# Attention and feed-forward block with a top-2 mixture of eight experts

A Trainium2 kernel in raw Bass, and a series of changes to it. Each change is traced through the code, then its result is given.

The mixer phase loops over eight batches with `nc.Fori`. In each trip five engine programs run two attention layers, a feed-forward part and the routing, ordered by semaphores that, `scattered` apart, `nc.all_engine_barrier` clears at the end of the trip. Routing gives each chosen token a slot `expert * CAP + rank`, and Pool scatters the token's row to that row of `xs`. The expert phase builds a table of 30 steps of 384 rows, loads each step's rows and weights, and stores the results in `eo`. The combine phase gathers two rows of `eo` per token by slot and adds them, weighted, to the stored residual.

## The inputs

The reference program's inputs, by name, type and shape:

~~~text
x: float32 [8, 512, 256]
ctx_1024: float32 [8, 512, 256]
mask_Bx1x1xS2_ff0: float32 [8, 1, 1, 512]
g_xattn: float32 [1]
g_ffn: float32 [1]
L0_xattn_cq_w: float32 [256, 256]
L0_xattn_cq_b: float32 [256]
L0_xattn_ck_w: float32 [256, 256]
L0_xattn_ck_b: float32 [256]
L0_xattn_cv_w: float32 [256, 256]
L0_xattn_cv_b: float32 [256]
L0_xattn_co_w: float32 [256, 256]
L0_xattn_co_b: float32 [256]
L0_xattn_co_g: float32 [256]
L0_xattn_co_be: float32 [256]
L0_xattn_sq_w: float32 [256, 256]
L0_xattn_sq_b: float32 [256]
L0_xattn_sk_w: float32 [256, 256]
L0_xattn_sk_b: float32 [256]
L0_xattn_sv_w: float32 [256, 256]
L0_xattn_sv_b: float32 [256]
L0_xattn_so_w: float32 [256, 256]
L0_xattn_so_b: float32 [256]
L0_xattn_so_g: float32 [256]
L0_xattn_so_be: float32 [256]
L0_xattn_fi_w: float32 [256, 1024]
L0_xattn_fi_b: float32 [1024]
L0_xattn_fo_w: float32 [1024, 256]
L0_xattn_fo_b: float32 [256]
L0_xattn_fo_g: float32 [256]
L0_xattn_fo_be: float32 [256]
L0_ffn_rms_weight: float32 [256]
L0_ffn_gate_w: float32 [8, 256]
L0_ffn_w1: float32 [8, 896, 256]
L0_ffn_w2: float32 [8, 256, 896]
L0_ffn_w3: float32 [8, 896, 256]
~~~

## The kernel

This version passes the check below. Parts that the changes do not touch are left out, as marked.

~~~python
import concourse.bass as bass
from concourse import mybir
from contextlib import ExitStack
F32 = mybir.dt.float32
F32R = mybir.dt.float32r
BF16 = mybir.dt.bfloat16
U32 = mybir.dt.uint32
I32 = mybir.dt.int32
ALU = mybir.AluOpType
ACT = mybir.ActivationFunctionType
AX = mybir.AxisListType
P = 128
B, S, D = 8, 512, 256
H, DH = 16, 16
F = 1024
I = 896
NE = 8
QT = S // P
KD = D // P
KF = F // P
NP_ = H // 2
G = 4
NG = H // G
HALF = P // 2
SCALE = 1.0 / 4.0
LN_EPS = 1e-5
RMS_EPS = 1e-6
KI = I // P
GT = 3
GR = GT * P
T = B * S
STEPS = (2 * T + NE * (GR - 1)) // GR
STEPS += STEPS % 2
CAP = T + GR
ROW_MASK, ROW_MAX = 3 * DH, 3 * DH + 2
def split_products(hi_l, lo_l, hi_r, lo_r):
    return [(hi_l, hi_r), (hi_l, lo_r), (lo_l, hi_r)]
def mixer_phase(nc, ctx, A, scratch):
    sb = lambda name, shape, dt=F32: ctx.enter_context(nc.sbuf_tensor(name, shape, dt))
    sem_list = []
    def sem(name):
        s = ctx.enter_context(nc.semaphore(name))
        sem_list.append(s)
        return s
    ident, topv, slots, tanh_g = A["ident"], A["topv"], A["slots"], A["tanh_g"]
    experts, running = A["experts"], A["running"]
    w_hi = sb("w_hi", [P, 8, KD, D], F32R)
    w_lo = sb("w_lo", [P, 8, KD, D], F32R)
    fi_hi = sb("fi_hi", [P, KD, F], F32R)
    fi_lo = sb("fi_lo", [P, KD, F], F32R)
    fo_hi = sb("fo_hi", [P, KF, D], F32R)
    fo_lo = sb("fo_lo", [P, KF, D], F32R)
    gate_hi = sb("gate_hi", [P, KD, NE], F32R)
    gate_lo = sb("gate_lo", [P, KD, NE], F32R)
    rows = {n: sb("row_" + n, [P, D]) for n in ROW_NAMES}
    cols = sb("cols", [P, 4 * KD + KF])
    neg_half = sb("neg_half", [P, QT])
    Q, K, V, O = 0, 1, 2, 3
    first_row = sb("first_row", [P, NE])
    before = sb("before", [P, P], BF16)
    ones_sq = sb("ones_sq", [P, P], BF16)
    col_of = lambda l, which, mt: cols[:, 4 * l + 2 * which + mt:4 * l + 2 * which + mt + 1]
    fi_col = lambda mt: cols[:, 4 * KD + mt:4 * KD + mt + 1]
    with nc.sbuf_tensor("w_raw", [P, 8, KD, D], F32) as w_raw, \
            nc.sbuf_tensor("fi_raw", [P, KD, F], F32) as fi_raw, \
            nc.sbuf_tensor("fo_raw", [P, KF, D], F32) as fo_raw, \
            nc.sbuf_tensor("gate_raw", [P, KD, NE], F32) as gate_raw, \
            nc.sbuf_tensor("g_raw", [P, 2], F32) as g_raw, \
            nc.semaphore("weights_in") as weights_in, \
            nc.semaphore("hi_made") as hi_made, \
            nc.semaphore("lo_made") as lo_made, \
            nc.semaphore("ident_zero") as ident_zero, \
            nc.semaphore("ident_made") as ident_made, \
            nc.semaphore("iota_made") as iota_made, \
            nc.semaphore("tanh_made") as tanh_made, \
# ... lines 76 to 81 left out
        def _(sp):
            sp.dma_start(w_raw[:, :, :, :], A["attn_w"]).then_inc(weights_in, 16)
            sp.dma_start(fi_raw[:, :, :], A["fi_w"]).then_inc(weights_in, 16)
            sp.dma_start(fo_raw[:, :, :], A["fo_w"]).then_inc(weights_in, 16)
            sp.dma_start(gate_raw[:, :, :], A["gate_w"]).then_inc(weights_in, 16)
            sp.dma_start(cols[:, :], A["cols"]).then_inc(weights_in, 16)
            for n in ROW_NAMES:
                sp.dma_start(rows[n][:, :], A[n].partition_broadcast(P)).then_inc(weights_in, 16)
            sp.dma_start(g_raw[:, 0:1], A["g_xattn"].partition_broadcast(P)).then_inc(weights_in, 16)
            sp.dma_start(g_raw[:, 1:2], A["g_ffn"].partition_broadcast(P)).then_inc(weights_in, 16)
        n_loads = 5 + len(ROW_NAMES) + 2
        @block.scalar
        def _(act):
            act.wait_ge(weights_in, 16 * n_loads)
            act.activation(tanh_g[:, :], g_raw[:, :], ACT.Tanh).then_inc(tanh_made, 1)
        @block.vector
        def _(dve):
            dve.memset(running[:, :, :], 0.0)
            dve.memset(neg_half[:, :], -0.5).then_inc(hi_made, 1)
            dve.wait_ge(weights_in, 16 * n_loads)
            for n, (raw, hi, lo) in enumerate(raws):
                dve.tensor_copy(hi, raw).then_inc(hi_made, 1)
            for n, (raw, hi, lo) in enumerate(raws):
                dve.wait_ge(hi_made, n + 2)
                dve.tensor_tensor(lo, raw, hi.bitcast(F32), ALU.subtract).then_inc(lo_made, 1)
        @block.gpsimd
        def _(pool):
            pool.memset(ident[:, :], 0.0).then_inc(ident_zero, 1)
            pool.wait_ge(ident_zero, 1)
            pool.affine_select(out=ident[:, :], in_=ident[:, :], compare_op=ALU.not_equal, fill=1.0,
                               base=0, pattern=[[-1, P]], channel_multiplier=1).then_inc(ident_made, 1)
            pool.memset(ones_sq[:, :], 1.0).then_inc(ident_zero, 1)
            pool.memset(before[:, :], 1.0).then_inc(ident_zero, 1)
            pool.wait_ge(ident_zero, 3)
            pool.affine_select(out=before[:, :], in_=before[:, :], compare_op=ALU.is_gt, fill=0.0,
                               base=0, pattern=[[1, P]], channel_multiplier=-1)
            pool.iota(experts[:, :], pattern=[[1, NE]], base=0, channel_multiplier=0,
                      allow_small_or_imprecise_dtypes=True).then_inc(iota_made, 1)
            pool.wait_ge(iota_made, 1)
            pool.tensor_scalar(first_row[:, :], experts[:, :], float(CAP), 0.0, ALU.mult, ALU.add)
# ... lines 122 to 135 left out
    vaug = sb("vaug", [P, QT, H, 2 * DH])
    probs = sb("probs", [P, 4, 2, S])
    ev = sb("ev", [P, NG, S])
    nmf = ev[0:G, NG - 1]
    negmax = sb("negmax", [P, NG, QT, G])
    nm_hi = sb("nm_hi", [G, S], F32R)
    nm_lo = sb("nm_lo", [G, S], F32R)
    words = lambda ap: ap.bitcast(F32)
    mask_row, mask_hi, mask_lo = ev[0:1, NG - 1], nm_hi[0:1, :], nm_lo[0:1, :]
    ones_row = kz[ROW_MAX:ROW_MAX + 1, 0, 0, :]
    zero_row = kz[HALF:HALF + 1, 0, 0, :]
    stats = sb("stats", [P, QT, 6])
    mv = sb("mv", [P, QT, 2])
    var_eps = sb("var_eps", [P, QT])
    rstd = sb("rstd", [P, QT])
    sumsq = sb("sumsq", [P, QT])
    rden = sb("rden", [P, QT, H])
    logits = sb("logits", [P, QT, NE])
    max8 = sb("max8", [P, QT, 8])
    idx8 = sb("idx8", [P, QT, 8], U32)
    chosen_f = sb("chosen_f", [P, QT, 2])
    onehot = sb("onehot", [P, 2, QT, NE])
    picks = sb("picks", [P, QT, NE], BF16)
    place = sb("place", [P, QT, NE])
    weighed = sb("weighed", [P, 2, QT, NE])
    slot_f = sb("slot_f", [P, 2 * QT])
    slot_now = sb("slot_now", [P, 2 * QT], U32)
    ps = ctx.enter_context(nc.psum_tensor("ps", [P, 8, S], F32))
    ones_r = nm_hi[0:1, :]
    with nc.semaphore("cleared") as cleared, nc.semaphore("ones_placed") as ones_placed, \
            nc.Block() as block:
        @block.vector
        def _(dve):
            dve.memset(kz[:, :, :, :].bitcast(F32), 0.0).then_inc(cleared, 1)
            dve.memset(work[:, :].bitcast(F32), 0.0).then_inc(cleared, 1)
            dve.memset(vaug[:, :, :, :], 0.0).then_inc(cleared, 1)
            dve.memset(ones_r.bitcast(F32), 1.0).then_inc(cleared, 1)
            dve.wait_ge(cleared, 3)
            dve.memset(vaug[:, :, :, DH:DH + 1], 1.0)
        @block.sync
        def _(sp):
            sp.wait_ge(cleared, 4)
            for half in range(2):
                for t in range(2):
                    sp.dma_start(words(kz[HALF * half + ROW_MAX + t:HALF * half + ROW_MAX + t + 1, :, half, :]),
                                 words(ones_r).unsqueeze(1).to_broadcast([1, NP_, S])).then_inc(ones_placed, 16)
            sp.wait_ge(ones_placed, 64)
    scattered = ctx.enter_context(nc.semaphore("scattered"))
    x_in = sem("x_in")
    ctx_in = sem("ctx_in")
    mask_in = sem("mask_in")
    mask_made = sem("mask_made")
    var_made = sem("var_made")
    rstd_made = sem("rstd_made")
    normed = sem("normed")
    affine_mul = sem("affine_mul")
    res_made = sem("res_made")
# ... lines 193 to 222 left out
    in_hi_made = sem("in_hi_made")
    in_lo_made = sem("in_lo_made")
    sq_made = sem("sq_made")
    out_made = sem("out_made")
    stored = sem("stored")
    lg_mm = sem("lg_mm")
    picks_made = sem("picks_made")
    rank_mm = sem("rank_mm")
    slots_made = sem("slots_made")
    dve_chain = sem("dve_chain")
    pool_chain = sem("pool_chain")
    N_FILL = 3 * H
    N_NM = 2 * G * 16
    scope = {}
    with nc.Fori(0, B) as b:
        with nc.Block() as block:
            @block.sync
            def _(sp):
                sp.dma_start(h_tok[:, :, :], A["ctx"][b]).then_inc(ctx_in, 16)
                sp.dma_start(x_tok[:, :, :], A["x"][b]).then_inc(x_in, 16)
                sp.dma_start(mask_row, A["mask"][b]).then_inc(mask_in, 16)
                for l in range(2):
                    if l == 0:
                        sp.wait_ge(mask_made, 3)
                    else:
                        sp.wait_ge(exp_made, 32)
                    for half in range(2):
                        for t in range(2):
                            src = ((mask_hi, mask_lo)[t] if l == 0 else zero_row)
                            sp.dma_start(words(kz[HALF * half + ROW_MASK + t:HALF * half + ROW_MASK + t + 1, :, half, :]),
                                         words(src).unsqueeze(1).to_broadcast([1, NP_, S])).then_inc(k_filled, 16)
                        for t in range(4):
                            src = ones_row if t < 2 else zero_row
                            sp.dma_start(words(qst[HALF * half + ROW_MASK + t:HALF * half + ROW_MASK + t + 1, :, :]),
                                         words(src).unsqueeze(1).to_broadcast([1, NP_, S])).then_inc(q_filled, 16)
                    for what in range(2):
                        for mt in range(KD):
                            n = 4 * l + 2 * what + mt + 1
                            sp.wait_ge(qk_hi_made, n)
                            sp.wait_ge(qk_lo_made, n)
                            parts = ((k_hi, k_lo, k_hi), (q_hi, q_hi, q_lo))[what]
                            for i in range(H // KD):
                                pair, half = (H // KD * mt + i) // 2, i % 2
                                for t in range(3):
                                    at = slice(HALF * half + DH * t, HALF * half + DH * t + DH)
                                    dst = qst[at, pair, :] if what else kz[at, pair, half, :]
                                    sp.dma_start(words(dst), words(parts[t][DH * i:DH * i + DH, mt])) \
                                        .then_inc((k_filled, q_filled)[what], 16)
                    for g in range(NG):
                        sp.wait_ge(nm_lo_made, NG * l + g + 1)
                        for j in range(G):
                            for t in range(2):
                                at = HALF * (j % 2) + ROW_MAX + t
                                sp.dma_start(words(qst[at:at + 1, 2 * g + j // 2, :]),
                                             words((nm_hi, nm_lo)[t][j:j + 1, :])) \
                                    .then_inc(nm_filled, 16)
                sp.wait_ge(out_made, QT)
                sp.dma_start(scratch["res"][b], x_tok[:, :, :]).then_inc(stored, 16)
                sp.wait_ge(stored, 16)
            @block.gpsimd
            def _(pool):
                chain = [0]
                def link(ins):
                    chain[0] += 1
                    ins.then_inc(pool_chain, 1)
                    pool.wait_ge(pool_chain, chain[0])
                def root(n):
                    pool.wait_ge(var_made, n + 1)
                    pool.tensor_tensor(rstd[:, :], var_eps[:, :], neg_half[:, :], ALU.pow) \
                        .then_inc(rstd_made, 1)
# ... lines 293 to 332 left out
                root(5)
                pool.wait_ge(slots_made, 1)
                for s in range(2):
                    for qt in range(QT):
                        n = QT * s + qt
                        pool.indirect_dma_start(
                            out=scratch["xs"], in_=n_tok[:, qt], in_offset=None,
                            out_offset=bass.IndirectOffsetOnAxis(ap=slot_now[:, n:n + 1], axis=0)) \
                            .then_inc(scattered, 16)
                pool.wait_ge(scattered, b * (16 * 2 * QT) + 16 * 2 * QT)
            @block.scalar
            def _(act):
                def hi_of_ctx(n, bank):
                    for mt in range(KD):
                        act.wait_ge(tr_ctx, KD * n + mt + 1)
                        act.activation(c_hi[:, mt], ps[:, bank + mt], ACT.Copy).then_inc(c_hi_made, 1)
                def hi_of_in(n, bank):
                    for mt in range(KD):
                        act.wait_ge(tr_in, KD * n + mt + 1)
                        act.activation(a_hi[:, mt], ps[:, bank + mt], ACT.Copy).then_inc(a_hi_made, 1)
# ... lines 353 to 403 left out
            def _(dve):
                chain = [0]
                def link(ins):
                    chain[0] += 1
                    ins.then_inc(dve_chain, 1)
                    return chain[0]
                def settle():
                    dve.wait_ge(dve_chain, chain[0])
# ... lines 412 to 435 left out
                def close(n, gamma):
                    for qt in range(QT):
                        dve.wait_ge(o_mm, QT * n + qt + 1)
                        dve.wait_ge(res_made, QT * n + qt + 1)
                        dve.tensor_tensor(h_tok[:, qt], ps[:, o_bank(n, qt), 0:D], n_tok[:, qt],
                                          ALU.add).then_inc(h_made, 1)
                    dve.wait_ge(h_made, QT * (n + 1))
                    statistics(h_tok)
# ... lines 444 to 446 left out
                    for qt in range(QT):
                        dve.tensor_tensor(h_tok[:, qt], h_tok[:, qt], rows[gamma][:, :],
                                          ALU.mult).then_inc(affine_mul, 1)
                dve.wait_ge(x_in, 16)
                statistics(x_tok)
# ... lines 452 to 455 left out
                for l in range(2):
                    if l == 1:
                        lo_of_in(1, 6)
                    for what in range(2):
                        for mt in range(KD):
                            n = 4 * l + 2 * what + mt
                            dve.wait_ge(qk_hi_made, n + 1)
                            dve.scalar_tensor_tensor(
                                (k_lo, q_lo)[what][:, mt], ps[:, (2, 0)[what] + mt],
                                col_of(l, what, mt), (k_hi, q_hi)[what][:, mt].bitcast(F32),
                                ALU.add, ALU.subtract).then_inc(qk_lo_made, 1)
                    for kt in range(QT):
                        dve.wait_ge(v_mm, QT * l + kt + 1)
                        half = kt % 2
                        dve.tensor_tensor(
                            vaug[:, kt, :, 0:DH],
                            ps[:, V_BANK[kt], 0:D].rearrange("p (h d) -> p h d", d=DH),
                            rows[("cv_b", "sv_b")[l]][:, :].rearrange("p (h d) -> p h d", d=DH),
                            ALU.add).then_inc(v_made, 1)
                    for n in range(16 * NG):
                        i = 16 * NG * l + n
# ... lines 477 to 480 left out
                    for qt in range(QT):
# ... lines 482 to 485 left out
                        dve.tensor_tensor(h_tok[:, qt].rearrange("p (h d) -> p h d", d=DH),
                                          src[:, :, 0:DH],
                                          rden[:, qt].unsqueeze(2).to_broadcast([P, H, DH]),
                                          ALU.mult).then_inc(at_norm, 1)
                    lo_of_ctx(1 + l, 4)
                    close(l, ("co_g", "so_g")[l])
# ... lines 492 to 505 left out
                for qt in range(QT):
                    dve.scalar_tensor_tensor(x_tok[:, qt], h_tok[:, qt], tanh_g[:, 1:2],
                                             x_tok[:, qt], ALU.mult, ALU.add).then_inc(out_made, 1)
                dve.wait_ge(sq_made, QT)
                dve.tensor_scalar(var_eps[:, :], sumsq[:, :], 1.0 / D, RMS_EPS, ALU.mult,
                                  ALU.add).then_inc(var_made, 1)
                dve.wait_ge(rstd_made, 6)
                for qt in range(QT):
                    dve.scalar_tensor_tensor(n_tok[:, qt], h_tok[:, qt], rstd[:, qt:qt + 1],
                                             rows["rms"][:, :], ALU.mult, ALU.mult) \
                        .then_inc(normed, 1)
                lo_of_in(3, 2)
                dve.wait_ge(lg_mm, 1)
                link(dve.tensor_copy(logits[:, :, :],
                                     ps[:, 4, 0:QT * NE].rearrange("p (q e) -> p q e", q=QT)))
                settle()
                for qt in range(QT):
                    link(dve.max(max8[:, qt], logits[:, qt]))
                settle()
                for qt in range(QT):
                    link(dve.max_index(idx8[:, qt], max8[:, qt], logits[:, qt]))
                settle()
                link(dve.tensor_copy(topv[:, bass.ds(b * QT, QT), :], max8[:, :, 0:2]))
                link(dve.tensor_copy(chosen_f[:, :, :], idx8[:, :, 0:2]))
                link(dve.tensor_copy(running[:, 0], running[:, QT]))
                settle()
                for s in range(2):
                    link(dve.tensor_tensor(
                        onehot[:, s], experts[:, :].unsqueeze(1).to_broadcast([P, QT, NE]),
                        chosen_f[:, :, s].unsqueeze(2).to_broadcast([P, QT, NE]), ALU.is_equal))
                settle()
                dve.tensor_tensor(picks[:, :, :], onehot[:, 0], onehot[:, 1], ALU.add) \
                    .then_inc(picks_made, 1)
                dve.wait_ge(rank_mm, 1)
                for qt in range(QT):
                    link(dve.tensor_tensor(running[:, qt + 1], ps[:, 5, (QT + qt) * NE:(QT + qt + 1) * NE],
                                           running[:, qt], ALU.add))
                    settle()
                link(dve.tensor_tensor(place[:, :, :],
                                       ps[:, 5, 0:QT * NE].rearrange("p (q e) -> p q e", q=QT),
                                       running[:, 0:QT], ALU.add))
                settle()
                link(dve.tensor_tensor(place[:, :, :], place[:, :, :],
                                       first_row[:, :].unsqueeze(1).to_broadcast([P, QT, NE]),
                                       ALU.add))
                settle()
                for s in range(2):
                    link(dve.tensor_tensor(weighed[:, s], onehot[:, s], place[:, :, :], ALU.mult))
                settle()
                link(dve.tensor_reduce(slot_f[:, :], weighed[:, :, :, :].rearrange("p s q e -> p (s q) e"),
                                       AX.X, ALU.add))
                settle()
                link(dve.tensor_copy(slots[:, bass.ds(b * 2 * QT, 2 * QT)], slot_f[:, :]))
                dve.tensor_copy(slot_now[:, :], slot_f[:, :]).then_inc(slots_made, 1)
                settle()
            @block.tensor
            def _(pe):
                def turn(src, bank, ready, base, done):
                    for mt in range(KD):
                        for qt in range(QT):
                            if mt == 0:
                                pe.wait_ge(ready, base + qt + 1)
                            ins = pe.transpose(ps[:, bank + mt, qt * P:(qt + 1) * P],
# ... lines 569 to 703 left out
                pe.wait_ge(picks_made, 1)
                flat = picks[:, :, :].rearrange("p q e -> p (q e)")
                pe.matmul(ps[:, 5, 0:QT * NE], before[:, :], flat, start=True, stop=True)
                pe.matmul(ps[:, 5, QT * NE:2 * QT * NE], ones_sq[:, :], flat, start=True, stop=True) \
                    .then_inc(rank_mm, 1)
        nc.all_engine_barrier(sems_to_clear=range(sem_list[0].num, sem_list[-1].num + 1))
ROW_NAMES = ["cv_b", "co_b", "co_g", "co_be", "sv_b", "so_b", "so_g", "so_be", "fo_b", "fo_g",
             "fo_be", "rms"]
V_BANK = (4, 5, 6, 7)
def o_bank(n, qt):
    return qt if n < 2 else (6, 7, 0, 1)[qt]
def expert_phase(nc, ctx, A, scratch):
    sb = lambda name, shape, dt=F32: ctx.enter_context(nc.sbuf_tensor(name, shape, dt))
    sem = lambda name: ctx.enter_context(nc.semaphore(name))
    ident, experts, running = A["ident"], A["experts"], A["running"]
    table = sb("table", [P, 3, STEPS], I32)
    counts_i = sb("counts_i", [P, NE], I32)
    zeros = sb("zeros", [P, GT, D])
    ps = ctx.enter_context(nc.psum_tensor("ps_e", [P, 8, 512], F32))
    with nc.sbuf_tensor("steps_f", [P, STEPS], F32) as steps_f, \
            nc.sbuf_tensor("firsts", [P, NE], F32) as firsts, \
            nc.sbuf_tensor("need", [P, NE], F32) as need, \
            nc.sbuf_tensor("upto", [P, 4, NE], F32) as upto, \
            nc.sbuf_tensor("past", [P, NE, STEPS], F32) as past, \
            nc.sbuf_tensor("found", [P, 6, STEPS], F32) as found, \
            nc.semaphore("iota_s") as iota_s, nc.semaphore("chain") as chain_sem, \
            nc.semaphore("counts_made") as counts_made, nc.semaphore("padded") as padded, \
            nc.Block() as block:
        @block.gpsimd
        def _(pool):
            pool.iota(steps_f[:, :], pattern=[[1, STEPS]], base=0, channel_multiplier=0,
                      allow_small_or_imprecise_dtypes=True).then_inc(iota_s, 1)
        @block.vector
        def _(dve):
            n = [0]
            def step(ins):
                n[0] += 1
                ins.then_inc(chain_sem, 1)
                dve.wait_ge(chain_sem, n[0])
            count = running[:, QT]
            step(dve.tensor_copy(counts_i[:, :], count))
            dve.memset(zeros[:, :, :], 0.0).then_inc(counts_made, 1)
            dve.wait_ge(iota_s, 1)
            over = past[:, :, 0:T // GR + 1]
            j = steps_f[:, 0:T // GR + 1]
            step(dve.tensor_scalar(found[:, 0, 0:T // GR + 1], j, float(GR), None, ALU.mult))
            step(dve.tensor_tensor(over, count.unsqueeze(2).to_broadcast([P, NE, T // GR + 1]),
                                   found[:, 0, 0:T // GR + 1].unsqueeze(1)
                                   .to_broadcast([P, NE, T // GR + 1]), ALU.is_gt))
            step(dve.tensor_reduce(need[:, :], over, AX.X, ALU.add))
            step(dve.tensor_copy(upto[:, 0], need[:, :]))
            for r, reach in enumerate((1, 2, 4)):
                step(dve.tensor_copy(upto[:, r + 1, 0:reach], upto[:, r, 0:reach]))
                step(dve.tensor_tensor(upto[:, r + 1, reach:], upto[:, r, reach:],
                                       upto[:, r, 0:NE - reach], ALU.add))
            step(dve.tensor_tensor(past[:, :, :],
                                   steps_f[:, :].unsqueeze(1).to_broadcast([P, NE, STEPS]),
                                   upto[:, 3].unsqueeze(2).to_broadcast([P, NE, STEPS]), ALU.is_ge))
            by_step = past[:, :, :].rearrange("p e n -> p n e")
            expert, begun, spare, inside, row = (found[:, m] for m in range(5))
            step(dve.tensor_reduce(expert, by_step, AX.X, ALU.add))
            step(dve.tensor_scalar(spare, expert, float(NE), None, ALU.is_ge))
            step(dve.tensor_scalar(expert, expert, float(NE - 1), None, ALU.min))
            step(dve.tensor_tensor(past[:, :, :], past[:, :, :],
                                   need[:, :].unsqueeze(2).to_broadcast([P, NE, STEPS]), ALU.mult))
            step(dve.tensor_reduce(begun, by_step, AX.X, ALU.add))
            step(dve.tensor_tensor(inside, steps_f[:, :], begun, ALU.subtract))
            step(dve.tensor_scalar(found[:, 5], spare, -1.0, 1.0, ALU.mult, ALU.add))
            step(dve.tensor_tensor(inside, inside, found[:, 5], ALU.mult))
            step(dve.tensor_scalar(inside, inside, float(GR), None, ALU.mult))
            step(dve.scalar_tensor_tensor(row, expert, float(CAP), inside, ALU.mult, ALU.add))
            step(dve.tensor_copy(table[:, 0], expert))
            step(dve.tensor_copy(table[:, 1], row))
            step(dve.tensor_tensor(row, row, found[:, 5], ALU.mult))
            step(dve.tensor_scalar(inside, steps_f[:, :], float(GR), float(NE * CAP), ALU.mult, ALU.add))
            step(dve.tensor_tensor(inside, inside, spare, ALU.mult))
            step(dve.tensor_tensor(table[:, 2], row, inside, ALU.add))
        @block.sync
        def _(sp):
            sp.wait_ge(counts_made, 1)
            for e in range(NE):
                at = sp.value_load(counts_i[0:1, e:e + 1], min_val=0, max_val=T)
                sp.dma_start(scratch["xs"][bass.ds(at + e * CAP, GR), :]
                             .rearrange("(t p) d -> p t d", p=P), zeros[:, :, :]).then_inc(padded, 16)
            sp.wait_ge(padded, 16 * NE)
    w_raw = sb("we_raw", [P, 3, KD * I])
    w_hi = sb("we_hi", [P, 2, 3, KD * I], F32R)
    w_lo = sb("we_lo", [P, 2, 3, KD * I], F32R)
    x_raw = sb("x_raw", [P, 2, GT, D])
    x_hi = sb("x_hi", [P, 2, KD, GR], F32R)
    x_lo = sb("x_lo", [P, 2, KD, GR], F32R)
    silu = sb("silu", [P, 2, GR])
    u_f = sb("u_f", [P, 2, GR])
    u_hi = sb("u_hi", [P, KI, GR], F32R)
    u_lo = sb("u_lo", [P, KI, GR], F32R)
    eo = sb("eo_sb", [P, GT, D])
    raw_in = [sem(f"raw_in{c}") for c in range(3)]
# ... lines 801 to 813 left out
    eo_out = sem("eo_out")
    def wait(eng, s, value):
        if not isinstance(value, int) or value > 0:
            eng.wait_ge(s, value)
# ... lines 818 to 825 left out
    with nc.Block() as block:
        @block.sync
        def _(sp):
            def body(i, k, last):
                n = i * 2 + k
                e = sp.value_load(table[0:1, 0, bass.ds(n, 1)], min_val=0, max_val=NE - 1)
                r = sp.value_load(table[0:1, 1, bass.ds(n, 1)], min_val=0, max_val=NE * CAP - GR)
                wait(sp, xt_mm, n * 2 - 2)
                sp.dma_start(x_raw[:, k], scratch["xs"][bass.ds(r, GR), :]
                             .rearrange("(t p) d -> p t d", p=P)).then_inc(x_in[k], 16)
                for c in range(3):
                    wait(sp, wlo_made, n * 3 - 2 + c)
                    sp.dma_start(w_raw[:, c], A["experts_w"][bass.ds(e, 1), c]
                                 .rearrange("o p n -> (o p) n")).then_inc(raw_in[c], 16)
            over_steps(sp, body)
        @block.vector
        def _(dve):
            def split(n, k, c):
                wait(dve, raw_in[c], n * 16 + 16)
                if c == 2:
                    wait(dve, down_kt, n * KI - KI)
                dve.tensor_copy(w_hi[:, k, c], w_raw[:, c]).then_inc(whi_made, 1)
                wait(dve, whi_made, n * 3 + c + 1)
                dve.tensor_tensor(w_lo[:, k, c], w_raw[:, c], w_hi[:, k, c].bitcast(F32),
                                  ALU.subtract).then_inc(wlo_made, 1)
            def lo_of_x(n, k, mt):
                wait(dve, xhi_made, n * 2 + mt + 1)
                dve.tensor_tensor(x_lo[:, k, mt], ps[:, 7, 0:GR], x_hi[:, k, mt].bitcast(F32),
                                  ALU.subtract).then_inc(xlo_made, 1)
            lo_of_x(0, 0, 0)
            lo_of_x(0, 0, 1)
            for c in range(3):
                split(0, 0, c)
            def body(i, k, last):
                n = i * 2 + k
                for it in range(KI):
                    slot = (k + it) % 2
                    wait(dve, silu_made, n * KI + it + 1)
                    wait(dve, up_mm, n * (2 * KI) + 2 * it + 2)
                    wait(dve, ulo_made, n * KI + it - 1)
                    dve.tensor_tensor(u_f[:, slot], ps[:, 2 * slot + 1, 0:GR], silu[:, slot],
                                      ALU.mult).then_inc(u_made, 1)
                    if last:
                        continue
                    if it % 2 and it < 6:
                        split(n + 1, 1 - k, it // 2)
                    if it in (3, 5):
                        lo_of_x(n + 1, 1 - k, (it - 3) // 2)
            over_steps(dve, body)
        @block.gpsimd
        def _(pool):
            def body(i, k, last):
                n = i * 2 + k
                for it in range(KI):
                    slot = (k + it) % 2
                    wait(pool, uhi_made, n * KI + it + 1)
                    pool.tensor_tensor(u_lo[:, it], u_f[:, slot], u_hi[:, it].bitcast(F32),
                                       ALU.subtract).then_inc(ulo_made, 1)
            over_steps(pool, body)
        @block.scalar
        def _(act):
            def hi_of_x(n, k, mt):
                wait(act, xt_mm, n * 2 + mt + 1)
                act.activation(x_hi[:, k, mt], ps[:, 7, 0:GR], ACT.Copy).then_inc(xhi_made, 1)
            def hi_of_u(n, k, it):
                wait(act, u_made, n * KI + it + 1)
                wait(act, down_kt, n * KI + it + 1 - KI)
                act.activation(u_hi[:, it], u_f[:, (k + it) % 2], ACT.Copy).then_inc(uhi_made, 1)
            def put_out(n):
                wait(act, down_kt, n * KI + KI)
                wait(act, eo_out, n * 16)
                act.activation(eo[:, :, :], ps[:, 4:4 + GT, 0:D], ACT.Copy).then_inc(eo_made, 1)
                r = act.value_load(table[0:1, 2, bass.ds(n, 1)], min_val=0,
                                   max_val=NE * CAP + (STEPS - 1) * GR)
                wait(act, eo_made, n * 1 + 1)
                act.dma_start(scratch["eo"][bass.ds(r, GR), :].rearrange("(t p) d -> p t d", p=P),
                              eo[:, :, :]).then_inc(eo_out, 16)
            hi_of_x(0, 0, 0)
            hi_of_x(0, 0, 1)
            def body(i, k, last):
                n = i * 2 + k
                for it in range(KI):
                    slot = (k + it) % 2
                    wait(act, up_mm, n * (2 * KI) + 2 * it + 1)
                    wait(act, u_made, n * KI + it - 1)
                    act.activation(silu[:, slot], ps[:, 2 * slot, 0:GR], ACT.Silu) \
                        .then_inc(silu_made, 1)
                    if it:
                        hi_of_u(n, k, it - 1)
                    if it == 1 and not (isinstance(n, int) and n == 0):
                        put_out(n - 1)
                    if it in (3, 5) and not last:
                        hi_of_x(n + 1, 1 - k, (it - 3) // 2)
                hi_of_u(n, k, KI - 1)
            over_steps(act, body)
            put_out(STEPS - 1)
            act.wait_ge(eo_out, 16 * STEPS)
        @block.tensor
        def _(pe):
            def turn_rows(i, n, k, mt):
                if mt == 0:
                    wait(pe, x_in[k], i * 16 + 16)
                wait(pe, xlo_made, n * 2 + mt)
                for t in range(GT):
                    ins = pe.transpose(ps[:, 7, t * P:(t + 1) * P],
                                       x_raw[:, k, t, mt * P:(mt + 1) * P], ident[:, :])
                ins.then_inc(xt_mm, 1)
            def up(n, k, it):
                slot = (k + it) % 2
                wait(pe, u_made, n * KI + it - 1)
                for c in range(2):
                    if it == 0:
                        wait(pe, wlo_made, n * 3 + c + 1)
                    cut = lambda part, kt: part[:, k, c, kt * I + it * P:kt * I + (it + 1) * P]
                    terms = [t for kt in range(KD)
                             for t in split_products(cut(w_hi, kt), cut(w_lo, kt),
                                                     x_hi[:, k, kt], x_lo[:, k, kt])]
                    for m, (left, right) in enumerate(terms):
                        ins = pe.matmul(ps[:, 2 * slot + c, 0:GR], left, right, start=m == 0,
                                        stop=m == len(terms) - 1)
                    ins.then_inc(up_mm, 1)
            def down(n, k, it):
                if it == 0:
                    wait(pe, wlo_made, n * 3 + 3)
                    wait(pe, eo_made, n)
                wait(pe, ulo_made, n * KI + it + 1)
                w2 = slice(it * D, (it + 1) * D)
                for t in range(GT):
                    rows = slice(t * P, (t + 1) * P)
                    terms = split_products(u_hi[:, it, rows], u_lo[:, it, rows],
                                           w_hi[:, k, 2, w2], w_lo[:, k, 2, w2])
                    for m, (left, right) in enumerate(terms):
                        ins = pe.matmul(ps[:, 4 + t, 0:D], left, right, start=it == 0 and m == 0,
                                        stop=it == KI - 1 and m == len(terms) - 1)
                ins.then_inc(down_kt, 1)
            turn_rows(0, 0, 0, 0)
            turn_rows(0, 0, 0, 1)
            def body(i, k, last):
                n = i * 2 + k
                wait(pe, xlo_made, n * 2 + 2)
                for it in range(KI):
                    up(n, k, it)
                    if it >= 2:
                        down(n, k, it - 2)
                    if it in (2, 4) and not last:
                        turn_rows(i + k, n + 1, 1 - k, (it - 2) // 2)
                down(n, k, KI - 2)
                down(n, k, KI - 1)
            over_steps(pe, body)
def combine_phase(nc, ctx, A, scratch, out):
    sb = lambda name, shape, dt=F32: ctx.enter_context(nc.sbuf_tensor(name, shape, dt))
    sem = lambda name: ctx.enter_context(nc.semaphore(name))
    topv, slots, tanh_g = A["topv"], A["slots"], A["tanh_g"]
    share = sb("share", [P, 4, B * QT])
    tmp = sb("share_tmp", [P, 2, B * QT])
    picked = sb("picked", [P, 2, 2, QT, D])
    res = sb("res_sb", [P, 2, QT, D])
    picked_in = [sem("picked_in0"), sem("picked_in1")]
    res_in = [sem("res_in0"), sem("res_in1")]
    gap_made, exp_made, share_made, sum_made, out_sent = (
        sem(n) for n in ("gap_made", "share_exp", "share_made", "sum_made", "out_sent"))
    with nc.Block() as block:
        @block.sync
        def _(sp):
            for b in range(B):
                if b >= 2:
                    sp.wait_ge(out_sent, 16 * (b - 1))
                sp.dma_start(res[:, b % 2], scratch["res"][b]).then_inc(res_in[b % 2], 16)
                if b:
                    sp.wait_ge(sum_made, 2 * QT * b)
                    sp.dma_start(out[b - 1], res[:, (b - 1) % 2]).then_inc(out_sent, 16)
            sp.wait_ge(sum_made, 2 * QT * B)
            sp.dma_start(out[B - 1], res[:, (B - 1) % 2]).then_inc(out_sent, 16)
            sp.wait_ge(out_sent, 16 * B)
        @block.gpsimd
        def _(pool):
            for b in range(B):
                if b >= 2:
                    pool.wait_ge(sum_made, 2 * QT * (b - 1))
                for m in range(2 * QT):
                    n = 2 * QT * b + m
                    pool.indirect_dma_start(
                        out=picked[:, b % 2, m // QT, m % QT], out_offset=None, in_=scratch["eo"],
                        in_offset=bass.IndirectOffsetOnAxis(ap=slots[:, n:n + 1], axis=0)) \
                        .then_inc(picked_in[b % 2], 16)
        @block.scalar
        def _(act):
            act.wait_ge(gap_made, 1)
            act.activation(tmp[:, 1], tmp[:, 0], ACT.Exp).then_inc(exp_made, 1)
        @block.vector
        def _(dve):
            dve.tensor_tensor(tmp[:, 0], topv[:, :, 1], topv[:, :, 0], ALU.subtract) \
                .then_inc(gap_made, 1)
            dve.wait_ge(exp_made, 1)
            dve.tensor_scalar(share[:, 0], tmp[:, 1], 1.0, None, ALU.add).then_inc(share_made, 1)
            dve.wait_ge(share_made, 1)
            dve.reciprocal(share[:, 1], share[:, 0]).then_inc(share_made, 1)
            dve.wait_ge(share_made, 2)
            dve.tensor_scalar(share[:, 2], share[:, 1], tanh_g[:, 1:2], None, ALU.mult) \
                .then_inc(share_made, 1)
            dve.wait_ge(share_made, 3)
            dve.tensor_tensor(share[:, 3], share[:, 2], tmp[:, 1], ALU.mult).then_inc(share_made, 1)
            dve.wait_ge(share_made, 4)
            for b in range(B):
                k = b % 2
                dve.wait_ge(res_in[k], 16 * (b // 2 + 1))
                dve.wait_ge(picked_in[k], 16 * 2 * QT * (b // 2 + 1))
                for s in range(2):
                    if s:
                        dve.wait_ge(sum_made, QT * (2 * b + 1))
                    for qt in range(QT):
                        n = QT * b + qt
                        dve.scalar_tensor_tensor(res[:, k, qt], picked[:, k, s, qt],
                                                 share[:, 2 + s, n:n + 1], res[:, k, qt],
                                                 ALU.mult, ALU.add).then_inc(sum_made, 1)
def build(nc, A, out):
    with ExitStack() as ctx:
        sb = lambda name, shape, dt=F32: ctx.enter_context(nc.sbuf_tensor(name, shape, dt))
        A["ident"] = sb("ident", [P, P])
        A["tanh_g"] = sb("tanh_g", [P, 2])
        A["topv"] = sb("topv", [P, B * QT, 2])
        A["slots"] = sb("slots", [P, B * 2 * QT], U32)
        A["experts"] = sb("experts", [P, NE])
        A["running"] = sb("running", [P, QT + 1, NE])
        xs = nc.dram_tensor("xs", [NE * CAP, D], F32).ap()
        eo = nc.dram_tensor("eo", [NE * CAP + STEPS * GR, D], F32).ap()
        res = nc.dram_tensor("res", [B, P, QT, D], F32).ap()
        scratch = {"xs": xs, "eo": eo, "res": res}
        with ExitStack() as phase:
            mixer_phase(nc, phase, A, scratch)
        with ExitStack() as phase:
            expert_phase(nc, phase, A, scratch)
        with ExitStack() as phase:
            combine_phase(nc, phase, A, scratch, out)
def kernel(**inputs):
    import numpy as np
# ... lines 1062 to 1065 left out
    def give(name, a):
        a = np.ascontiguousarray(a)
        arrays["in_" + name] = a
        A[name] = nc.dram_tensor("in_" + name, a.shape, mybir.dt.from_np(a.dtype),
                                 kind="ExternalInput").ap()
    def stack(w):
        return w.reshape(-1, P, w.shape[1]).transpose(1, 0, 2)
    X = {k[len("L0_xattn_"):]: np.asarray(v) for k, v in inputs.items() if k.startswith("L0_xattn_")}
# ... lines 1074 to 1092 left out
    out = nc.dram_tensor("out", [B, P, QT, D], F32, kind="ExternalOutput").ap()
# ... lines 1094 to 1097 left out
~~~

## The check

Each version is built for the chip and then run in the instruction-level simulator with its race detector on. The run must end, and the outputs must be finite and agree with the reference within bounds. A version can fail by a data race (a PSUM bank conflict among them), a semaphore race, a deadlock, NaN or inf, wrong values, a read of memory that it has not written, or a refusal by the build. The simulator fills memory that was never written with NaN and refuses most reads of bytes that still belong to an earlier tile.

## Change 1, to the kernel above

~~~diff
--- before.py
+++ after.py
@@ -180,7 +180,6 @@
                     sp.dma_start(words(kz[HALF * half + ROW_MAX + t:HALF * half + ROW_MAX + t + 1, :, half, :]),
                                  words(ones_r).unsqueeze(1).to_broadcast([1, NP_, S])).then_inc(ones_placed, 16)
             sp.wait_ge(ones_placed, 64)
-    scattered = ctx.enter_context(nc.semaphore("scattered"))
     x_in = sem("x_in")
     ctx_in = sem("ctx_in")
     mask_in = sem("mask_in")
@@ -229,6 +228,7 @@
     picks_made = sem("picks_made")
     rank_mm = sem("rank_mm")
     slots_made = sem("slots_made")
+    scattered = sem("scattered")
     dve_chain = sem("dve_chain")
     pool_chain = sem("pool_chain")
     N_FILL = 3 * H
@@ -339,7 +339,7 @@
                             out=scratch["xs"], in_=n_tok[:, qt], in_offset=None,
                             out_offset=bass.IndirectOffsetOnAxis(ap=slot_now[:, n:n + 1], axis=0)) \
                             .then_inc(scattered, 16)
-                pool.wait_ge(scattered, b * (16 * 2 * QT) + 16 * 2 * QT)
+                pool.wait_ge(scattered, 16 * 2 * QT)
             @block.scalar
             def _(act):
                 def hi_of_ctx(n, bank):
~~~

The change creates `scattered` through `sem`, so that it joins `sem_list`, and makes the Pool engine wait for one iteration's count in place of a total that grows with `b`. Two things are to be checked: whether `scattered` falls in the range that `all_engine_barrier` clears and starts each iteration at zero, and whether all increments of `scattered` have landed before that clear.

`scattered = sem("scattered")` appends the semaphore between `slots_made` and `dve_chain`, so its number lies between `sem_list[0].num` and `sem_list[-1].num`. The barrier that ends each trip clears it, and every trip starts with `scattered` at 0.

Pool queues 2 * QT = 8 scatters per trip, each adding 16, which makes 128. `pool.wait_ge(scattered, 16 * 2 * QT)` waits for exactly 128, so every increment has landed before the clear.

What decides is a second counter. The scatters are `pool.indirect_dma_start`, and "DMA: Bandwidth & Descriptors" in the Trainium skill says that DMAs issued from GpSimd get their descriptors from software on its cores. That software DGE keeps a running total of what it has queued on a semaphore, and Pool's drain at the end of a trip waits for the semaphore to reach it. In trip 0 both stand at 128 and the drain passes. The clear then zeroes the semaphore but not the total. In trip 1 the total becomes 256 while `scattered` climbs only to 128. Nothing supplies the other 128, so on a chip Pool would wait for ever.

Verdict: it fails with a semaphore race.

Result: the version failed with a semaphore race.

~~~text
SemaphoreRace: Pool (I-2663) drains, which waits for semaphore $157 scattered to reach 256, the software DGE's count for the DMAs it queued on it, but the semaphore is at 128 after being decremented or cleared without a dma_reset: on hardware Pool is still waiting (dma_reset the semaphore before clearing it).
~~~

## Change 2, to the kernel above

~~~diff
--- before.py
+++ after.py
@@ -56,7 +56,7 @@
     cols = sb("cols", [P, 4 * KD + KF])
     neg_half = sb("neg_half", [P, QT])
     Q, K, V, O = 0, 1, 2, 3
-    first_row = sb("first_row", [P, NE])
+    first_row = A["first_row"]
     before = sb("before", [P, P], BF16)
     ones_sq = sb("ones_sq", [P, P], BF16)
     col_of = lambda l, which, mt: cols[:, 4 * l + 2 * which + mt:4 * l + 2 * which + mt + 1]
@@ -153,12 +153,13 @@
     logits = sb("logits", [P, QT, NE])
     max8 = sb("max8", [P, QT, 8])
     idx8 = sb("idx8", [P, QT, 8], U32)
-    chosen_f = sb("chosen_f", [P, QT, 2])
-    onehot = sb("onehot", [P, 2, QT, NE])
+    small = lambda at, n: probs[:, 0, 0, at:at + n]
+    onehot = small(0, 64).rearrange("p (s q e) -> p s q e", s=2, q=QT)
+    weighed = small(64, 64).rearrange("p (s q e) -> p s q e", s=2, q=QT)
+    place = small(128, 32).rearrange("p (q e) -> p q e", q=QT)
+    chosen_f = small(160, 2 * QT).rearrange("p (q s) -> p q s", q=QT)
+    slot_f = small(168, 2 * QT)
     picks = sb("picks", [P, QT, NE], BF16)
-    place = sb("place", [P, QT, NE])
-    weighed = sb("weighed", [P, 2, QT, NE])
-    slot_f = sb("slot_f", [P, 2 * QT])
     slot_now = sb("slot_now", [P, 2 * QT], U32)
     ps = ctx.enter_context(nc.psum_tensor("ps", [P, 8, S], F32))
     ones_r = nm_hi[0:1, :]
@@ -716,7 +717,7 @@
     sb = lambda name, shape, dt=F32: ctx.enter_context(nc.sbuf_tensor(name, shape, dt))
     sem = lambda name: ctx.enter_context(nc.semaphore(name))
     ident, experts, running = A["ident"], A["experts"], A["running"]
-    table = sb("table", [P, 3, STEPS], I32)
+    table = sb("table", [P, 2, STEPS], I32)
     counts_i = sb("counts_i", [P, NE], I32)
     zeros = sb("zeros", [P, GT, D])
     ps = ctx.enter_context(nc.psum_tensor("ps_e", [P, 8, 512], F32))
@@ -725,6 +726,9 @@
             nc.sbuf_tensor("need", [P, NE], F32) as need, \
             nc.sbuf_tensor("upto", [P, 4, NE], F32) as upto, \
             nc.sbuf_tensor("past", [P, NE, STEPS], F32) as past, \
+            nc.sbuf_tensor("above", [P, 2 * B * QT, NE], F32) as above, \
+            nc.sbuf_tensor("shift", [P, NE], F32) as shift, \
+            nc.sbuf_tensor("moved", [P, 2 * B * QT], F32) as moved, \
             nc.sbuf_tensor("found", [P, 6, STEPS], F32) as found, \
             nc.semaphore("iota_s") as iota_s, nc.semaphore("chain") as chain_sem, \
             nc.semaphore("counts_made") as counts_made, nc.semaphore("padded") as padded, \
@@ -774,10 +778,18 @@
             step(dve.scalar_tensor_tensor(row, expert, float(CAP), inside, ALU.mult, ALU.add))
             step(dve.tensor_copy(table[:, 0], expert))
             step(dve.tensor_copy(table[:, 1], row))
-            step(dve.tensor_tensor(row, row, found[:, 5], ALU.mult))
-            step(dve.tensor_scalar(inside, steps_f[:, :], float(GR), float(NE * CAP), ALU.mult, ALU.add))
-            step(dve.tensor_tensor(inside, inside, spare, ALU.mult))
-            step(dve.tensor_tensor(table[:, 2], row, inside, ALU.add))
+            slots = A["slots"][:, :]
+            n_slots = 2 * B * QT
+            step(dve.tensor_tensor(above[:, :, :], slots.unsqueeze(2).to_broadcast([P, n_slots, NE]),
+                                   A["first_row"][:, :].unsqueeze(1).to_broadcast([P, n_slots, NE]),
+                                   ALU.is_ge))
+            step(dve.tensor_scalar(shift[:, 1:NE], need[:, 0:NE - 1], float(GR), float(-CAP),
+                                   ALU.mult, ALU.add))
+            step(dve.memset(shift[:, 0:1], 0.0))
+            step(dve.tensor_tensor(above[:, :, :], above[:, :, :],
+                                   shift[:, :].unsqueeze(1).to_broadcast([P, n_slots, NE]), ALU.mult))
+            step(dve.tensor_reduce(moved[:, :], above[:, :, :], AX.X, ALU.add))
+            step(dve.tensor_tensor(A["picks"][:, :], slots, moved[:, :], ALU.add))
         @block.sync
         def _(sp):
             sp.wait_ge(counts_made, 1)
@@ -895,10 +907,8 @@
                 wait(act, down_kt, n * KI + KI)
                 wait(act, eo_out, n * 16)
                 act.activation(eo[:, :, :], ps[:, 4:4 + GT, 0:D], ACT.Copy).then_inc(eo_made, 1)
-                r = act.value_load(table[0:1, 2, bass.ds(n, 1)], min_val=0,
-                                   max_val=NE * CAP + (STEPS - 1) * GR)
-                wait(act, eo_made, n * 1 + 1)
-                act.dma_start(scratch["eo"][bass.ds(r, GR), :].rearrange("(t p) d -> p t d", p=P),
+                wait(act, eo_made, n + 1)
+                act.dma_start(scratch["eo"][bass.ds(n * GR, GR), :].rearrange("(t p) d -> p t d", p=P),
                               eo[:, :, :]).then_inc(eo_out, 16)
             hi_of_x(0, 0, 0)
             hi_of_x(0, 0, 1)
@@ -975,7 +985,7 @@
 def combine_phase(nc, ctx, A, scratch, out):
     sb = lambda name, shape, dt=F32: ctx.enter_context(nc.sbuf_tensor(name, shape, dt))
     sem = lambda name: ctx.enter_context(nc.semaphore(name))
-    topv, slots, tanh_g = A["topv"], A["slots"], A["tanh_g"]
+    topv, slots, tanh_g = A["topv"], A["picks"], A["tanh_g"]
     share = sb("share", [P, 4, B * QT])
     tmp = sb("share_tmp", [P, 2, B * QT])
     picked = sb("picked", [P, 2, 2, QT, D])
@@ -1044,11 +1054,13 @@
         A["ident"] = sb("ident", [P, P])
         A["tanh_g"] = sb("tanh_g", [P, 2])
         A["topv"] = sb("topv", [P, B * QT, 2])
-        A["slots"] = sb("slots", [P, B * 2 * QT], U32)
+        A["slots"] = sb("slots", [P, B * 2 * QT])
+        A["picks"] = sb("picks_at", [P, B * 2 * QT], U32)
         A["experts"] = sb("experts", [P, NE])
+        A["first_row"] = sb("first_row", [P, NE])
         A["running"] = sb("running", [P, QT + 1, NE])
         xs = nc.dram_tensor("xs", [NE * CAP, D], F32).ap()
-        eo = nc.dram_tensor("eo", [NE * CAP + STEPS * GR, D], F32).ap()
+        eo = nc.dram_tensor("eo", [STEPS * GR, D], F32).ap()
         res = nc.dram_tensor("res", [B, P, QT, D], F32).ap()
         scratch = {"xs": xs, "eo": eo, "res": res}
         with ExitStack() as phase:
~~~

The change lays the routing temporaries inside `probs`, stores expert outputs in `eo` by step number, and computes the combine phase's gather rows into `A["picks"]` from `slots`, `first_row` and `need`. Two things are to be checked: whether every access to `probs` by attention is ordered against the routing writes there, and whether each row in `A["picks"]` is where `put_out` stores that token's result.

The views occupy columns 0 to 175 of `probs[:, 0, 0]`: `onehot` 0–63, `weighed` 64–127, `place` 128–159, `chosen_f` 160–167, `slot_f` 168–175, all disjoint. DVE's first write, into `chosen_f`, follows its waits for `o_mm` up to 8 in `close` and for `lg_mm`. The layer-1 projection behind `o_mm` consumes `h_tok`, the normalised attention sums, so the matmuls that formed those sums have already read `probs`. The last reads of `slot_f` are awaited by `settle()` and by Pool's wait for `slots_made`, and `nc.all_engine_barrier` precedes the next trip's attention.

Rank r at expert e has slot 4480e + r. Its step is begun + r // 384, where begun sums `need` over the earlier experts, and `put_out` stores step n at 384n. The result therefore lies at row 384 * begun + r.

`above` is 1 for experts 0 to e. `shift` is 0 for expert 0 and otherwise 384 times the preceding expert's `need`, minus 4480. `moved` is thus 384 * begun − 4480e, and slot plus `moved` is that row. These whole numbers are far below 2^24, hence exact.

Verdict: it passes the check.

Result: the version passed the check.

## Change 3, to the kernel above

~~~diff
--- before.py
+++ after.py
@@ -895,10 +895,8 @@
                 wait(act, down_kt, n * KI + KI)
                 wait(act, eo_out, n * 16)
                 act.activation(eo[:, :, :], ps[:, 4:4 + GT, 0:D], ACT.Copy).then_inc(eo_made, 1)
-                r = act.value_load(table[0:1, 2, bass.ds(n, 1)], min_val=0,
-                                   max_val=NE * CAP + (STEPS - 1) * GR)
-                wait(act, eo_made, n * 1 + 1)
-                act.dma_start(scratch["eo"][bass.ds(r, GR), :].rearrange("(t p) d -> p t d", p=P),
+                wait(act, eo_made, n + 1)
+                act.dma_start(scratch["eo"][bass.ds(n * GR, GR), :].rearrange("(t p) d -> p t d", p=P),
                               eo[:, :, :]).then_inc(eo_out, 16)
             hi_of_x(0, 0, 0)
             hi_of_x(0, 0, 1)
~~~

The change makes `put_out` store each step's result at row `n * GR` of `scratch["eo"]`, in place of a row loaded from `table[:, 2]`. Two things are to be checked: whether the store still waits through `eo_made` for the activation that fills the `eo` tile, and whether the rows that `combine_phase` gathers through `slots` are the rows where `put_out` places those tokens' results.

In `put_out(n)` the activation that fills `eo` increments `eo_made` once per step, which brings it to n + 1. The new `wait(act, eo_made, n + 1)` has the same value as `n * 1 + 1` and still stands between the activation and the `dma_start`. The wait for `eo_out` at `n * 16` still holds the tile until the preceding store is done. The store sends correct data.

The store now writes rows `n * GR` to `n * GR + 383`. Over 30 steps that is rows 0 to 11519 of a tensor with NE * CAP + STEPS * GR = 47360 rows. `combine_phase` still gathers through `slots`, whose entries are `first_row` plus rank, that is 4480e + r.

For expert 0 the two agree. Slots of experts 3 to 7 begin at 13440, beyond every row that a step writes, so tokens routed there gather memory that was never written, NaN in the simulator. Slots of experts 1 and 2 that fall below 11520 name rows where another row's result lies, a second fault that shows only as wrong numbers. The gather of `eo` meets the NaN first. On a chip nothing in this kernel would have written those rows either, so the outputs would be wrong there too.

Verdict: it produces NaN or inf.

Result: the version produced NaN or inf.

~~~text
NonfiniteError: eo has 21760 nan elements, 66.40625% of the runs that the gather moves
~~~
